# A change to a kernel

A Trainium2 kernel in raw Bass. Each change is traced through the code before it is run; then its result is given, and at the end why.

## The inputs

From the reference program:

~~~python
kernel_name = 'mk_adj_preln_d4_adj_r2_4ffe2e'
~~~

The reference program's inputs, by name, type and shape:

~~~text
x: float32 [1354, 256]
adj: float32 [1354, 1354]
L0_gnn_weight: float32 [256, 256]
L0_gnn_learnable_diag_1: float32 [256]
L0_gnn_bias: float32 [256]
L1_gnn_W_sa: float32 [256, 256]
L1_gnn_a_sa: float32 [1, 512]
L1_gnn_W_gcnb: float32 [256, 256]
L1_gnn_b_gcnb: float32 [256]
L1_gnn_Wa: float32 [1, 512]
L1_gnn_ba: float32 [1]
L1_gnn_Wb: float32 [1, 512]
L1_gnn_bb: float32 [1]
L2_gnn_W1: float32 [256, 64]
L2_gnn_W2: float32 [64, 64]
L2_gnn_W3: float32 [256, 64]
L2_gnn_U1: float32 [2, 256, 256]
L2_gnn_U2: float32 [2, 256, 256]
L2_gnn_U3: float32 [2, 256, 256]
L2_gnn_gamma: float32 [256]
L2_gnn_beta: float32 [256]
L3_gnn_W: float32 [256, 256]
L3_gnn_b: float32 [256]
~~~

## The kernel

This version passes the check below. Parts that the changes do not touch are left out, as marked.

~~~python
from contextlib import ExitStack
import concourse.bass as bass
from concourse import mybir
P = 128
ALU = mybir.AluOpType
ACT = mybir.ActivationFunctionType
F32 = mybir.dt.float32
BF16 = mybir.dt.bfloat16
F16 = mybir.dt.float16
I32 = mybir.dt.int32
U32 = mybir.dt.uint32
AX_X = mybir.AxisListType.X
BANK = 512
LN_EPS = 1e-5
SOFT_EPS = 1e-5
SLOPE = 0.01
# ... lines 17 to 22 stand in the diff
CLIP_LO, CLIP_HI = 0.04, 0.9
HUGE = 1e30
def gnn_stack(nc, x, adj, w0, diag1, bias0, w_sa, a_sa, w_gcnb, b_gcnb, wa, ba, wb, bb,
              w1, w2, w3, u1, u2, u3, gamma, beta, w_l3, b_l3, out):
    N, D = x.shape
    NT = -(-N // P)
    TAIL = N - (NT - 1) * P
    C = D // P
    A = w1.shape[1]
    GROUPS = [range(g, min(g + 4, NT)) for g in range(0, NT, 4)]
    SLICES = [(s, min(BANK, N - s)) for s in range(0, N, BANK)]
    LEAST = (1.0 - P_NUC) / N * 0.999
    def rows(t):
        return P if t < NT - 1 else TAIL
    def width(group):
        return sum(rows(t) for t in group)
    with ExitStack() as ctx:
        def sb(name, shape, dt=F32):
            return ctx.enter_context(nc.sbuf_tensor(name, shape, dt))
        def sem(name):
            return ctx.enter_context(nc.semaphore(name))
        ctx.enter_context(nc.allow_non_contiguous_dma(reason="weight columns, a few hundred words"))
        adjT = sb("adjT", [P, NT, N])
        probs = sb("probs", [P, NT, N])
        wide = sb("wide", [P, 5672])
        xres = sb("xres", [P, NT, D])
        h = sb("h", [P, NT, D])
        y = sb("y", [P, NT, D])
        hT = sb("hT", [P, C, N])
        gT = sb("gT", [P, 2 * NT * P])
        wb1 = sb("wb1", [P, C, 2 * D])
        wb2 = sb("wb2", [P, C, 2 * D + 5])
        rowv = sb("rowv", [P, 3, D])
        part = sb("part", [P, 2, D])
# ... lines 57 to 63 stand in the diff
        sq32 = sb("sq32", [P, 2, 32])
        flag = sb("flag", [1, 8])
        flag_i = sb("flag_i", [1, 2], I32)
        gates = sb("gates", [P, NT, 2])
        gpre = sb("gpre", [P, NT, 3])
        ps = ctx.enter_context(nc.psum_tensor("ps", [P, 8, BANK], F32))
        psf = ps[:].rearrange("p b n -> p (b n)")
        x2_dram = nc.dram_tensor("x2_rows", (N, D), F32).ap()
        v0 = wide[:, 0:NT * (D + 2)].rearrange("p (t n) -> p t n", n=D + 2)
        hh1 = wide[:, NT * (D + 2):NT * (2 * D + 3)].rearrange("p (t n) -> p t n", n=D + 1)
        fb = wide[:, 0:NT * 2 * D].rearrange("p (t n) -> p t n", n=2 * D)
        x3 = wide[:, 0:NT * D].rearrange("p (t n) -> p t n", n=D)
        scratch = xres[:].rearrange("p t n -> p (t n)")
        masked = scratch[:, 0:N]
        qT = scratch[0:A, 0:N]
        tie = scratch[:, N:N + N // 2].bitcast(BF16)
        order = scratch[:, N + N // 2:2 * N].bitcast(F16)
# ... lines 81 to 84 left out
        pT = gT[:].rearrange("p (s t n) -> p s t n", s=2, t=NT)
        yflat = y[:].rearrange("p t n -> p (t n)")
        wsaT = yflat[:, 0:C * D].rearrange("p (c n) -> p c n", c=C)
        w_left = yflat[:, C * D:C * D + C * P].rearrange("p (c n) -> p c n", c=C)
# ... lines 89 to 95 stand in the diff
        lo_mhi, hi_mlo, probe_mass, verdicts, chosen, gaps = map(pair, "lo hi probe reached s1 w1".split())
        x_in = sem("x_in")
        adj_in = [sem(f"adj_in{t}") for t in range(NT)]
        l0_in = sem("l0_in")
# ... lines 100 to 110 left out
        ones_set = sem("ones_set")
        stats_set = sem("stats_set")
        scale_ready = sem("scale_ready")
        std_ready = sem("std_ready")
        rstd_ready = sem("rstd_ready")
        h_ready = sem("h_ready")
        rows_turned = sem("rows_turned")
        hT_ready = sem("hT_ready")
        adj_turned = sem("adj_turned")
        adjT_ready = sem("adjT_ready")
        wd_ready = sem("wd_ready")
        hw_made = sem("hw_made")
        hw_taken = sem("hw_taken")
        v_made = sem("v_made")
        v_taken = sem("v_taken")
# ... lines 126 to 128 left out
        wsa_turned = sem("wsa_turned")
        wsaT_ready = sem("wsaT_ready")
# ... lines 131 to 147 left out
        mix_ready = sem("mix_ready")
        sig_ready = sem("sig_ready")
# ... lines 150 to 159 left out
        part_ready = sem("part_ready")
        part_added = sem("part_added")
        masked_ready = sem("masked_ready")
        p_turned = sem("p_turned")
        pT_ready = sem("pT_ready")
        ax_made = sem("ax_made")
        ax_taken = sem("ax_taken")
        ax_added = sem("ax_added")
        xa_turned = sem("xa_turned")
        xaT_ready = sem("xaT_ready")
        xu_made = sem("xu_made")
        xu_taken = sem("xu_taken")
        sfb_made = sem("sfb_made")
        w3_turned = sem("w3_turned")
        w3T_ready = sem("w3T_ready")
        x2_biased = sem("x2_biased")
        norm_ready = sem("norm_ready")
# ... lines 177 to 180 left out
        l3_taken = sem("l3_taken")
        d_ready = sem("d_ready")
        dnode_ready = sem("dnode_ready")
        out_ready = sem("out_ready")
# ... lines 185 to 190 stand in the diff
                self.eng, self.own, self.counts, self.base = eng, own, {}, None
            def link(self, ins):
                n = self.counts[self.own] = self.counts.get(self.own, 0) + 1
                ins.then_inc(self.own, 1)
                self.eng.wait_ge(self.own, n if self.base is None else self.base + n)
            def tell(self, ins, other):
                n = self.counts[other] = self.counts.get(other, 0) + 1
                ins.then_inc(other, 1)
                self.eng.wait_ge(other, n)
        adj_rows = [adj[t * P:t * P + rows(t), :] for t in range(NT)]
        def row_tiles(dram):
            full = (NT - 1) * P
# ... lines 203 to 209 left out
        def _(sp):
            xm, xt = row_tiles(x)
            sp.dma_start(xres[:, 0:NT - 1, :], xm).then_inc(x_in, 16)
            sp.dma_start(xres[0:TAIL, NT - 1, :], xt).then_inc(x_in, 16)
            for t in range(NT):
                sp.dma_start(probs[0:rows(t), t, :], adj_rows[t]).then_inc(adj_in[t], 16)
            sp.wait_ge(v_taken, NT)
            for k, u in enumerate((u1, u2)):
                sp.dma_start(wb1[:, :, k * D:(k + 1) * D], chunks(u[0])).then_inc(u12_in, 16)
# ... lines 219 to 221 left out
            for t in range(NT):
                sp.wait_ge(x2_ready, t + 1)
                sp.dma_start(x2_dram[t * P:t * P + rows(t), :], xres[0:rows(t), t, :]).then_inc(x2_out, 16)
            sp.wait_ge(gu_made, 2 * NT)
            for s in range(STEPS):
                sp.dma_start(wb1[:, :, s * D:(s + 1) * D], chunks(u3[s])).then_inc(u3_in, 16)
# ... lines 228 to 231 left out
            sp.wait_ge(sfb_made, NT)
            sp.wait_ge(x2_out, 16 * NT)
            xm, xt = row_tiles(x2_dram)
            sp.dma_start(x3[:, 0:NT - 1, :], xm).then_inc(x2_in, 16)
            sp.dma_start(x3[0:TAIL, NT - 1, :], xt).then_inc(x2_in, 16)
            for t in range(NT):
                sp.wait_ge(out_ready, t + 1)
                sp.dma_start(out[t * P:t * P + rows(t), :], xres[0:rows(t), t, :]).then_inc(y_out, 16)
            sp.wait_ge(y_out, 16 * NT)
        @block.gpsimd
        def _(pool):
            ch = Chain(pool, pool_step)
            ch.link(nc.gpsimd.memset(ident[:], 0.0))
            ch.tell(nc.gpsimd.affine_select(out=ident[:], in_=ident[:], compare_op=ALU.not_equal, fill=1.0,
                                            base=0, pattern=[[-1, P]], channel_multiplier=1), ident_ready)
# ... lines 247 to 249 left out
            pool.wait_ge(h_ready, NT)
# ... lines 251 to 254 left out
            def add_part(n, t):
                r = rows(t)
                pool.wait_ge(part_ready, n + 1)
# ... lines 258 to 279 left out
        def _(pe):
            def bank(b, r, n, at=0):
                return ps[0:r, b, at:at + n]
            def product(dst, pairs):
                for k, (lhsT, rhs) in enumerate(pairs):
                    last = pe.matmul(dst, lhsT, rhs, start=(k == 0), stop=(k == len(pairs) - 1))
                return last
            def turn_rows(k):
                for g, group in enumerate(GROUPS):
                    pe.wait_ge(h_ready, NT * k + group[-1] + 1)
                    for c in range(C):
                        for q, t in enumerate(group):
                            r = rows(t)
                            last = pe.transpose(bank(g * C + c, P, r, q * P), h[0:r, t, c * P:(c + 1) * P],
                                                ident[0:r, 0:r])
                        last.then_inc(rows_turned, 1)
            def adj_pairs(it, rhs, lhs=adjT, n=None):
                r = rows(it)
# ... lines 298 to 303 stand in the diff
                for jt in range(NT):
                    if jt == 0:
# ... lines 306 to 312 stand in the diff
                        r = rows(t)
                        last = pe.transpose(bank(ring[n % 8], rows(jt), r, q * P),
                                            probs[0:r, t, jt * P:jt * P + rows(jt)], ident[0:r, 0:r])
                    last.then_inc(adj_turned, 1)
                    n += 1
            pe.wait_ge(adjT_ready, n)
            pe.wait_ge(l1_in, 16 * 11)
            for e in range(C):
# ... lines 321 to 336 stand in the diff
                               [(wsaT[:, e, c * P:(c + 1) * P], cols[:, 2 * e:2 * e + 2]) for e in range(C)])
            last.then_inc(wlr_made, 1)
            pe.wait_ge(v_taken, NT)
            pe.wait_ge(hw_taken, NT)
            pe.wait_ge(wlr_ready, 1)
            pe.wait_ge(ones_set, 2)
            for it in range(NT):
                if it >= 8:
                    pe.wait_ge(l0_taken, it - 7)
                product(bank(it % 8, rows(it), D + 1), adj_pairs(it, v0, n=D + 1)).then_inc(l0_made, 1)
            pe.wait_ge(l0_taken, NT)
            turn_rows(1)
            pe.wait_ge(hT_ready, 12)
            for k, (s, w) in enumerate(SLICES):
                last = product(bank(5 + k, P, w), [(w_left[:, c, :], hT[:, c, s:s + w]) for c in range(C)])
            last.then_inc(left_made, 1)
            for t in range(NT):
                r, b = rows(t), 2 * (t % 2)
                hs = [hT[:, c, t * P:t * P + r] for c in range(C)]
                if t >= 2:
                    pe.wait_ge(xg_taken, t - 1)
                product(bank(b + 1, r, D + 5), [(hs[c], wb2[:, c, D:2 * D + 5]) for c in range(C)]).then_inc(xg_made, 1)
                if t >= 2:
                    pe.wait_ge(hh_taken, t - 1)
                product(bank(b, r, D), [(hs[c], wb2[:, c, 0:D]) for c in range(C)]).then_inc(hh_made, 1)
# ... lines 362 to 364 left out
            for it in range(NT):
                if it >= 8:
                    pe.wait_ge(xb_taken, it - 7)
                product(bank(it % 8, rows(it), D + 2), adj_pairs(it, v0, n=D + 2)).then_inc(xb_made, 1)
            pe.wait_ge(xb_taken, NT)
            pe.wait_ge(attn_ready, NT)
            for it in range(NT):
                if it >= 8:
                    pe.wait_ge(mix_ready, it - 7)
                product(bank(it % 8, rows(it), D + 1), adj_pairs(it, hh1, lhs=probs, n=D + 1)).then_inc(xa_made, 1)
            def logits(step):
                def project(w, src, b0):
                    for k, (s, n) in enumerate(SLICES):
                        product(bank(b0 + k, A, n),
                                [(w[:, c, :], src[:, c, s:s + n]) for c in range(C)]).then_inc(qk_made, 1)
                project(w13[:, :, 0:A], hT, 0)
                project(w13[:, :, A:2 * A], hT, 3)
                pe.wait_ge(qk_taken, 9 * step + 3)
                for k, (s, n) in enumerate(SLICES):
                    product(bank(k, A, n), [(w2s[:], qT[:, s:s + n])]).then_inc(qk_made, 1)
                pe.wait_ge(qk_taken, 9 * step + 9)
                for it in range(NT):
                    if it >= 2:
                        pe.wait_ge(exp_ready, NT * step + it - 1)
                    for k, (s, n) in enumerate(SLICES):
                        last = product(bank(4 * (it % 2) + k, rows(it), n),
                                       [(qwT[:, it * P:it * P + rows(it)], kT[:, s:s + n])])
                    last.then_inc(logits_made, 1)
                pe.wait_ge(exp_ready, NT * (step + 1))
            def weights_times(step):
                for t in range(NT):
                    r = rows(t)
                    m = step * NT + t
                    pe.wait_ge(masked_ready, m + 1)
# ... lines 399 to 439 left out
            for t in range(NT):
                r = rows(t)
                for k, w in enumerate((wb1, wb2)):
                    job = 2 * t + k
                    if t >= 2:
                        pe.wait_ge((part_ready, gu_taken)[k], t - 1)
# ... lines 446 to 452 left out
            for t in range(NT):
                r = rows(t)
                if t >= 4:
                    pe.wait_ge(xu_taken, t - 3)
                product(bank(t % 4, r, 2 * D),
                        [(hT[:, c, t * P:t * P + r], wb1[:, c, :]) for c in range(C)]).then_inc(xu_made, 1)
            pe.wait_ge(w3_in, 16)
            for e in range(C):
                for c in range(C):
                    last = pe.transpose(bank(4, P, P, c * D + e * P), wl3[:, e, c * P:(c + 1) * P], ident[:])
            last.then_inc(w3_turned, 1)
            pe.wait_ge(xu_taken, NT)
            pe.wait_ge(w3T_ready, 1)
            for it in range(NT):
                r = rows(it)
                if it >= 4:
                    pe.wait_ge(part_ready, 2 * NT + 2 * (it - 3))
                product(bank(it % 4, r, 2 * D), adj_pairs(it, fb, n=2 * D) +
                        [(ident[0:r, 0:r], fb[0:r, it, :])]).then_inc(sfb_made, 1)
            pe.wait_ge(part_ready, 4 * NT)
            weights_times(1)
            pe.wait_ge(ax_added, NT)
            turn_rows(3)
            pe.wait_ge(hT_ready, 24)
# ... lines 477 to 490 left out
        def _(act):
            ch = Chain(act, act_step)
            act.dma_start(wb1[:, :, 0:D], chunks(w0)).then_inc(l0_in, 16)
            act.dma_start(cols[:, 6:6 + C], diag1.rearrange("(c p) -> p c", p=P)).then_inc(l0_in, 16)
# ... lines 495 to 503 left out
                              a_sa[0, s * D:(s + 1) * D].rearrange("(c p) -> p c", p=P)).then_inc(l1_in, 16)
            act.dma_start(rowv[:, 1, :], bcast(b_gcnb)).then_inc(l1_in, 16)
            act.dma_start(cols[:, 8:9], bcast(ba)).then_inc(l1_in, 16)
            act.dma_start(cols[:, 9:10], bcast(bb)).then_inc(l1_in, 16)
# ... lines 508 to 525 stand in the diff
                w = width(group)
                for jt in range(NT):
                    r = rows(jt)
                    act.wait_ge(adj_turned, n + 1)
# ... lines 530 to 542 stand in the diff
                if k < len(SLICES) - 1:
                    ch.link(ins)
                else:
                    ch.tell(ins, left_ready)
# ... lines 547 to 551 left out
            for t in range(NT):
                r = rows(t)
                ch.tell(nc.scalar.activation(probs[0:r, t, :], left[0:r, :], ACT.Identity,
                                             bias=gpre[0:r, t, 2:3]), score_ready)
            for t in range(NT):
                r = rows(t)
                act.wait_ge(leaky_ready, t + 1)
# ... lines 559 to 570 stand in the diff
                    b = 4 * (t % 2) * BANK
                    act.wait_ge(nmax_ready, NT * step + t + 1)
# ... lines 573 to 578 stand in the diff
                if n >= 2:
                    act.wait_ge(part_added, n - 1)
                ins = nc.scalar.activation(part[0:r, n % 2, :], src, ACT.Copy, scale=scale)
                parts[0] += 1
                return ins
            def turned_weights(step, t):
                r = rows(t)
                m = step * NT + t
                for g, group in enumerate(GROUPS):
                    job = 3 * m + g
                    act.wait_ge(p_turned, job + 1)
                    if m >= 2 and g == 0:
                        act.wait_ge(ax_made, m - 1)
                    full = [jt for jt in group if rows(jt) == P]
                    k = len(full)
                    src = ps[:, job % 6, 0:k * P].rearrange("p (q n) -> p q n", n=P)[:, :, 0:r]
                    ins = nc.scalar.copy(pT[:, m % 2, group[0]:group[0] + k, 0:r], src)
                    if k == len(group):
                        ch.tell(ins, pT_ready)
                    else:
                        ch.link(ins)
                        jt = group[-1]
# ... lines 601 to 606 stand in the diff
                    ch.tell(nc.scalar.copy(sxT[:, c, s:s + n], ps[:, 3 * c + k, 0:n]), sx_taken)
            for t in range(NT):
                r = rows(t)
                dr, dc = S["rinv"][0:r, t:t + 1], S["cinv"][0:r, t:t + 1]
# ... lines 611 to 618 left out
            for t in range(NT):
                r = rows(t)
                turned_weights(0, t)
                act.wait_ge(ax_made, t + 1)
                if t >= 2:
                    act.wait_ge(xa_turned, t - 1)
                ch.tell(nc.scalar.activation(xa_row[0:r, t % 2, :], ps[0:r, 6, 0:D], ACT.Copy,
                                             scale=S["kinv"][0:r, t:t + 1]), ax_taken)
                act.wait_ge(xa_turned, t + 1)
# ... lines 628 to 665 stand in the diff
            V = nc.vector
            ch.link(V.memset(stat[:], 1.0))
            ch.link(V.memset(top8[:], 1.0))
            ch.link(V.memset(gates[:], 0.0))
            ch.link(V.memset(gpre[:], 0.0))
            ch.link(V.memset(cols[:, 10:11], LN_EPS))
            ch.link(V.memset(sq32[:], 0.0))
            def stats_of(src, t):
# ... lines 674 to 688 stand in the diff
                    for c in range(C):
                        dve.wait_ge(rows_turned, 6 * k + g * C + c + 1)
                        ch.tell(V.tensor_copy(hT[:, c, g * BANK:g * BANK + w], ps[:, g * C + c, 0:w]), hT_ready)
# ... lines 692 to 698 stand in the diff
                ins = V.tensor_scalar(wb1[:, c, D:2 * D], wb1[:, c, 0:D], cols[:, 6 + c:7 + c], None, ALU.mult)
                if c < C - 1:
                    ch.link(ins)
# ... lines 702 to 715 stand in the diff
                ch.link(V.tensor_scalar(w_left[:, c, :], w_left[:, c, :], ps[:, 7, 2 * c:2 * c + 1], None, ALU.mult))
                ins = V.tensor_copy(wb2[:, c, 2 * D + 4:2 * D + 5], ps[:, 7, 2 * c + 1:2 * c + 2])
                if c < C - 1:
# ... lines 719 to 721 left out
            for t in range(NT):
                r = rows(t)
                dve.wait_ge(l0_made, t + 1)
# ... lines 725 to 731 stand in the diff
            ch.link(V.tensor_tensor(S["cinv"], S["cinv"], S["col2"], ALU.add))
            ch.link(V.tensor_scalar(S["cinv"], S["cinv"], 1.0, 1e-12, ALU.add, ALU.max))
            ch.link(V.reciprocal(S["cinv"], S["cinv"]))
            ch.link(V.tensor_scalar(S["dinv"], S["rowsum"], 1.0, None, ALU.add))
# ... lines 736 to 744 left out
            for t in range(NT):
                row = probs[0:rows(t), t, :]
# ... lines 747 to 772 left out
            def residual(t):
                r = rows(t)
                dve.wait_ge(sig_ready, t + 1)
                ch.tell(V.tensor_tensor(xres[0:r, t, :], xres[0:r, t, :], y[0:r, t, :], ALU.add), x2_ready)
                stats_of(xres[0:r, t, :], t)
            for t in range(NT + 1):
                if t < NT:
# ... lines 780 to 786 stand in the diff
                for k in range(9):
                    s, n = SLICES[k % 3]
                    dst = (qT, kT, qwT)[k // 3]
                    b = k if k < 6 else k - 6
                    dve.wait_ge(qk_made, 9 * step + k + 1)
                    ch.tell(V.tensor_copy(dst[:, s:s + n], ps[0:A, b, 0:n]), qk_taken)
            def maxima(step):
                for t in range(NT):
                    r = rows(t)
                    b = 4 * (t % 2) * BANK
                    dve.wait_ge(logits_made, NT * step + t + 1)
                    ch.tell(V.tensor_reduce(S["nmax"][0:r, t:t + 1], psf[0:r, b:b + N], AX_X, ALU.max, negate=True),
                            nmax_ready)
            def mass_above(c, limit, mass):
                for t in range(NT):
                    r = rows(t)
# ... lines 803 to 810 stand in the diff
                c.link(V.tensor_tensor(lo_mhi, lo_mhi, chosen, ALU.max))
                c.link(V.scalar_tensor_tensor(chosen, verdicts, HUGE, probe_mass, ALU.mult, ALU.max))
                c.link(V.tensor_tensor(hi_mlo, hi_mlo, chosen, ALU.min))
            def midpoint(c):
                c.link(V.tensor_tensor(S["w1"], S["hi"], S["lo"], ALU.subtract))
                c.link(V.scalar_tensor_tensor(S["probe"], S["w1"], 0.5, S["lo"], ALU.mult, ALU.add))
            def interpolate(c):
                c.link(V.tensor_tensor(gaps, hi_mlo, lo_mhi, ALU.subtract))
                c.link(V.scalar_tensor_tensor(S["f1"], S["lo"], AHEAD, S["mlo"], ALU.mult, ALU.add))
                c.link(V.tensor_tensor(S["f1"], S["f1"], S["goal"], ALU.subtract))
                c.link(V.reciprocal(S["f2"], S["w2"]))
                c.link(V.tensor_tensor(S["f1"], S["f1"], S["f2"], ALU.mult))
                c.link(V.tensor_scalar(S["f1"], S["f1"], CLIP_LO, CLIP_HI, ALU.max, ALU.min))
                c.link(V.tensor_tensor(S["f1"], S["f1"], S["w1"], ALU.mult))
                c.link(V.tensor_tensor(S["probe"], S["lo"], S["f1"], ALU.add))
            def threshold(c):
                for t in range(NT):
                    r = rows(t)
                    c.link(V.scalar_tensor_tensor(masked[0:r, :], probs[0:r, t, :], S["hi"][0:r, t:t + 1],
                                                  probs[0:r, t, :], ALU.is_lt, ALU.mult))
                    c.link(V.max(top8[0:r, 0, t, :], masked[0:r, :]))
                vals, sums = top8[:, 0, :, :], top8[:, 1, :, :]
                c.link(V.tensor_tensor(sums[:, :, 0], vals[:, :, 0], S["mhi"], ALU.add))
                for k in range(1, 8):
# ... lines 835 to 840 stand in the diff
                t8 = S["tstar"].unsqueeze(2).broadcast_to([P, NT, 8])
                c.link(V.tensor_tensor(sums, vals, t8, ALU.is_gt))
                c.link(V.tensor_tensor(sums, sums, vals, ALU.mult))
                c.link(V.tensor_reduce(S["above"], sums, AX_X, ALU.add))
                c.link(V.tensor_tensor(S["above"], S["above"], S["mhi"], ALU.add))
                c.link(V.tensor_tensor(S["allow"], S["goal"], S["above"], ALU.subtract))
# ... lines 847 to 854 stand in the diff
                ch.link(V.tensor_copy(S["mlo"], S["zsum"]))
# ... lines 856 to 910 stand in the diff
            search(1)
# ... lines 912 to 926 stand in the diff
                dve.wait_ge(norm_ready, t + 1)
                ch.link(V.tensor_tensor(y[0:r, t, :], y[0:r, t, :], rowv[0:r, 0, :], ALU.mult))
# ... lines 929 to 935 stand in the diff
                r = rows(t)
                dve.wait_ge(v3_made, t + 1)
                ch.tell(V.tensor_scalar(y[0:r, t, :], ps[0:r, t % 8, 0:D], S["dnode"][0:r, t:t + 1], None,
# ... lines 939 to 964 left out
~~~

## The check

Each version is built for the chip and then run in the instruction-level simulator with its race detector on. The run must end, and the outputs must be finite and agree with the reference within bounds. A version can fail by a data race, a semaphore race, a deadlock, NaN or inf, wrong values, a read of memory that it has not written, or a refusal by the build. The simulator fills memory that was never written with NaN and refuses most reads of bytes that still belong to an earlier tile. The race detector takes semaphore waits and drains, with what follows from them, as order. Queue order serves between TensorE's matmuls and transposes, except in the row-tile case below; on another engine it does not order a compute instruction's write after an earlier compute instruction's read, whatever the distance. It also counts as data races, when nothing orders them, two engines on one PSUM bank and 32-partition quadrant, reads included; two matmuls from different row tiles of one tiling mode into one bank and quadrant; and two Pool instructions in which different Q7 cores both read or both write the same 16 partitions, the cores being counted from each operand's start partition. A wait on an engine's compute instruction covers its earlier compute instructions. Most reads of SBUF or PSUM bytes last written under another tensor's name are refused, padding included.

## Change 1, to the kernel above

~~~diff
--- before.py
+++ after.py
@@ -17,6 +17,8 @@
 P_NUC = 0.9
 STEPS = 2
 PAIRS = (1, 5)
+SHARED = 3
+BELOW = 1.0 - 2.0 ** -24
 FULL_PROBES = 40
 FIRST_PROBE = 12.0
 AHEAD = 6.0
@@ -57,7 +59,8 @@
         w13 = sb("w13", [P, C, 2 * A])
         w2s = sb("w2s", [A, A])
         ident = sb("ident", [P, P])
-        stat = sb("stat", [P, 37, NT])
+        waste = sb("waste", [P, N], BF16)
+        stat = sb("stat", [P, 42, NT])
         bn6 = sb("bn6", [P, 6])
         top8 = sb("top8", [P, 2, NT, 8])
         cols = sb("cols", [P, 16])
@@ -89,7 +92,8 @@
         xa_row = wb2[:, 0, 0:2 * D].rearrange("p (s n) -> p s n", s=2)
         wl3 = wb2[:, 1, 0:2 * D].rearrange("p (s n) -> p s n", s=2)
         names = ("mean var std rstd shift rowsum col0 col1 col2 rinv cinv dnode zsum nmax goal least "
-                 "lo mhi hi mlo probe mass reached missed s1 s2 w1 w2 f1 f2 tstar allow kept kinv above open dinv").split()
+                 "lo mhi hi mlo probe mass reached missed s1 s2 w1 w2 f1 f2 tstar allow kept kinv above open dinv "
+                 "spred ssum ssign scount partial").split()
         S = {n: stat[:, i, :] for i, n in enumerate(names)}
         def pair(first):
             return stat[:, names.index(first):names.index(first) + 2, :]
@@ -185,6 +189,10 @@
         dve_step = sem("dve_step")
         act_step = sem("act_step")
         pool_step = sem("pool_step")
+        probe_ready = sem("probe_ready")
+        share_ready = sem("share_ready")
+        keep_step = [sem(f"keep_step{s}") for s in range(2)]
+        verify_step = [sem(f"verify_step{s}") for s in range(STEPS)]
         full_step = [sem(f"full_step{s}") for s in range(STEPS)]
         class Chain:
             def __init__(self, eng, own):
@@ -298,6 +306,17 @@
                 return [(lhs[0:rows(jt), jt, it * P:it * P + r], rhs[0:rows(jt), jt, 0:n]) for jt in range(NT)]
             pe.wait_ge(ident_ready, 1)
             turn_rows(0)
+            pe.wait_ge(wd_ready, 1)
+            pe.wait_ge(hT_ready, 6)
+            for t in range(NT):
+                r, b = rows(t), 2 * (t % 3)
+                hs = [hT[:, c, t * P:t * P + r] for c in range(C)]
+                if t >= 3:
+                    pe.wait_ge(hw_taken, t - 2)
+                product(bank(b, r, D), [(hs[c], wb1[:, c, 0:D]) for c in range(C)]).then_inc(hw_made, 1)
+                if t >= 3:
+                    pe.wait_ge(v_taken, t - 2)
+                product(bank(b + 1, r, D), [(hs[c], wb1[:, c, D:2 * D]) for c in range(C)]).then_inc(v_made, 1)
             ring = [6, 7, 0, 1, 2, 3, 4, 5]
             n = 0
             for group in GROUPS:
@@ -306,7 +325,8 @@
                         for t in group:
                             pe.wait_ge(adj_in[t], 16)
                     if n == 2:
-                        pe.wait_ge(hT_ready, 6)
+                        pe.wait_ge(hw_taken, NT)
+                        pe.wait_ge(v_taken, NT)
                     if n >= 8:
                         pe.wait_ge(adjT_ready, n - 7)
                     for q, t in enumerate(group):
@@ -321,16 +341,6 @@
                 for c in range(C):
                     last = pe.transpose(bank(6, P, P, e * D + c * P), wb2[:, c, e * P:(e + 1) * P], ident[:])
             last.then_inc(wsa_turned, 1)
-            pe.wait_ge(wd_ready, 1)
-            for t in range(NT):
-                r, b = rows(t), 2 * (t % 3)
-                hs = [hT[:, c, t * P:t * P + r] for c in range(C)]
-                if t >= 3:
-                    pe.wait_ge(hw_taken, t - 2)
-                product(bank(b, r, D), [(hs[c], wb1[:, c, 0:D]) for c in range(C)]).then_inc(hw_made, 1)
-                if t >= 3:
-                    pe.wait_ge(v_taken, t - 2)
-                product(bank(b + 1, r, D), [(hs[c], wb1[:, c, D:2 * D]) for c in range(C)]).then_inc(v_made, 1)
             pe.wait_ge(wsaT_ready, 1)
             for c in range(C):
                 last = product(bank(7, P, 2, 2 * c),
@@ -508,18 +518,24 @@
             act.dma_start(w13[:, :, 0:A], chunks(w1)).then_inc(l2_in, 16)
             act.dma_start(w13[:, :, A:2 * A], chunks(w3)).then_inc(l2_in, 16)
             act.dma_start(w2s[:], w2).then_inc(l2_in, 16)
-            def root(k):
-                act.wait_ge(scale_ready, k + 1)
-                ch.tell(nc.scalar.activation(S["std"], S["var"], ACT.Sqrt, bias=cols[:, 10:11]), std_ready)
-            def norm_rows(k, src):
-                act.wait_ge(rstd_ready, k + 1)
-                for t in range(NT):
+            def norm_rows(k, g, dst, src, func, done):
+                n, group = len(GROUPS) * k + g, GROUPS[g]
+                some = slice(group[0], group[-1] + 1)
+                act.wait_ge(scale_ready, n + 1)
+                ch.tell(nc.scalar.activation(S["std"][:, some], S["var"][:, some], ACT.Sqrt, bias=cols[:, 10:11]),
+                        std_ready)
+                act.wait_ge(rstd_ready, n + 1)
+                for t in group:
                     r = rows(t)
-                    ch.tell(nc.scalar.activation(h[0:r, t, :], src[0:r, t, :], ACT.Relu,
-                                                 bias=S["shift"][0:r, t:t + 1], scale=S["rstd"][0:r, t:t + 1]),
-                            h_ready)
-            root(0)
-            norm_rows(0, xres)
+                    ch.tell(nc.scalar.activation(dst[0:r, t, :], src[0:r, t, :], func,
+                                                 bias=S["shift"][0:r, t:t + 1], scale=S["rstd"][0:r, t:t + 1]), done)
+            for g in range(len(GROUPS)):
+                norm_rows(0, g, h, xres, ACT.Relu, h_ready)
+            act.wait_ge(ones_set, 1)
+            for t in range(NT):
+                r = rows(t)
+                act.wait_ge(v_made, t + 1)
+                ch.tell(nc.scalar.copy(v0[0:r, t, 0:D], ps[0:r, 2 * (t % 3) + 1, 0:D]), v_taken)
             ring = [6, 7, 0, 1, 2, 3, 4, 5]
             n = 0
             for g, group in enumerate(GROUPS):
@@ -530,13 +546,8 @@
                     ch.tell(nc.scalar.activation(adjT[0:r, jt, g * BANK:g * BANK + w], ps[0:r, ring[n % 8], 0:w],
                                                  ACT.Copy, accum_out=S[f"col{g}"][0:r, jt:jt + 1]), adjT_ready)
                     n += 1
-            act.wait_ge(ones_set, 1)
-            for t in range(NT):
-                r = rows(t)
-                act.wait_ge(v_made, t + 1)
-                ch.tell(nc.scalar.copy(v0[0:r, t, 0:D], ps[0:r, 2 * (t % 3) + 1, 0:D]), v_taken)
-            root(1)
-            norm_rows(1, xres)
+            for g in range(len(GROUPS)):
+                norm_rows(1, g, h, xres, ACT.Relu, h_ready)
             act.wait_ge(left_made, 1)
             for k, (s, w) in enumerate(SLICES):
                 ins = nc.scalar.copy(left[:, s:s + w], ps[:, 5 + k, 0:w])
@@ -559,12 +570,12 @@
                 ch.tell(nc.scalar.activation(probs[0:r, t, :], probs[0:r, t, :], ACT.Exp, scale=-1.0), exp1_ready)
             act.wait_ge(gates_pre, 1)
             ch.tell(nc.scalar.activation(gates[:], gates[:], ACT.Sigmoid), gates_ready)
-            for t in range(NT):
-                r = rows(t)
-                act.wait_ge(mix_ready, t + 1)
-                ch.tell(nc.scalar.activation(y[0:r, t, :], y[0:r, t, :], ACT.Sigmoid), sig_ready)
-            root(2)
-            norm_rows(2, xres)
+            for g, group in enumerate(GROUPS):
+                for t in group:
+                    r = rows(t)
+                    act.wait_ge(mix_ready, t + 1)
+                    ch.tell(nc.scalar.activation(y[0:r, t, :], y[0:r, t, :], ACT.Sigmoid), sig_ready)
+                norm_rows(2, g, h, xres, ACT.Relu, h_ready)
             def softmax_rows(step):
                 for t in range(NT):
                     r = rows(t)
@@ -573,6 +584,19 @@
                     ch.tell(nc.scalar.activation(probs[0:r, t, :], psf[0:r, b:b + N], ACT.Exp,
                                                  bias=S["nmax"][0:r, t:t + 1],
                                                  accum_out=S["zsum"][0:r, t:t + 1]), exp_ready)
+            def share_mass(n):
+                act.wait_ge(probe_ready, n + 1)
+                for t in range(NT - SHARED, NT):
+                    r = rows(t)
+                    limit = S["spred"][0:r, t:t + 1]
+                    ch.link(nc.scalar.activation(waste[0:r, :], probs[0:r, t, :], ACT.Relu, bias=limit,
+                                                 accum_out=S["ssum"][0:r, t:t + 1]))
+                    ins = nc.scalar.activation(waste[0:r, :], probs[0:r, t, :], ACT.Sign, bias=limit,
+                                               accum_out=S["ssign"][0:r, t:t + 1])
+                    if t < NT - 1:
+                        ch.link(ins)
+                    else:
+                        ch.tell(ins, share_ready)
             parts = [0]
             def part_out(src, scale, r):
                 n = parts[0]
@@ -601,6 +625,8 @@
                         ch.tell(nc.scalar.copy(pT[0:rows(jt), m % 2, jt, 0:r],
                                                ps[0:rows(jt), job % 6, k * P:k * P + r]), pT_ready)
             softmax_rows(0)
+            for k in range(1 + 2 * PAIRS[0]):
+                share_mass(k)
             for c in range(C):
                 for k, (s, n) in enumerate(SLICES):
                     act.wait_ge(sx_made, 3 * c + k + 1)
@@ -628,38 +654,38 @@
                 ch.tell(nc.scalar.copy(hT[:, :, t * P:t * P + r],
                                        ps[:, 7, 0:C * P].rearrange("p (c n) -> p c n", c=C)[:, :, 0:r]), xaT_ready)
             softmax_rows(1)
-            for t in range(NT):
-                r = rows(t)
-                act.wait_ge(xu_made, t + 1)
-                ch.tell(part_out(ps[0:r, t % 4, 0:D], 1.0, r), part_ready)
-                ch.tell(nc.scalar.copy(h[0:r, t, :], ps[0:r, t % 4, D:2 * D]), xu_taken)
-            act.wait_ge(w3_turned, 1)
-            act.wait_ge(xu_made, NT)
-            ch.tell(nc.scalar.copy(wb1[:, :, 0:D], ps[:, 4, :].rearrange("p (c n) -> p c n", c=C)), w3T_ready)
-            for t in range(NT):
-                r = rows(t)
-                dr, dc = S["rinv"][0:r, t:t + 1], S["cinv"][0:r, t:t + 1]
-                act.wait_ge(sfb_made, t + 1)
-                ch.tell(part_out(ps[0:r, t % 4, 0:D], dr, r), part_ready)
-                ch.tell(part_out(ps[0:r, t % 4, D:2 * D], dc, r), part_ready)
+            probes = 1 + 2 * PAIRS[1]
+            xu_probes, sfb_from = 2, 3
+            def spread(k, first, last):
+                if not first <= k <= last:
+                    return range(0)
+                n = last - first + 1
+                return range(NT * (k - first) // n, NT * (k - first + 1) // n)
+            for k in range(probes):
+                share_mass(1 + 2 * PAIRS[0] + k)
+                for t in spread(k, 0, xu_probes - 1):
+                    r = rows(t)
+                    act.wait_ge(xu_made, t + 1)
+                    ch.tell(part_out(ps[0:r, t % 4, 0:D], 1.0, r), part_ready)
+                    ch.tell(nc.scalar.copy(h[0:r, t, :], ps[0:r, t % 4, D:2 * D]), xu_taken)
+                if k == xu_probes:
+                    act.wait_ge(w3_turned, 1)
+                    ch.tell(nc.scalar.copy(wb1[:, :, 0:D], ps[:, 4, :].rearrange("p (c n) -> p c n", c=C)),
+                            w3T_ready)
+                for t in spread(k, sfb_from, probes - 1):
+                    r = rows(t)
+                    dr, dc = S["rinv"][0:r, t:t + 1], S["cinv"][0:r, t:t + 1]
+                    act.wait_ge(sfb_made, t + 1)
+                    ch.tell(part_out(ps[0:r, t % 4, 0:D], dr, r), part_ready)
+                    ch.tell(part_out(ps[0:r, t % 4, D:2 * D], dc, r), part_ready)
             for t in range(NT):
                 turned_weights(1, t)
-            root(3)
-            act.wait_ge(rstd_ready, 4)
-            for t in range(NT):
-                r = rows(t)
-                ch.tell(nc.scalar.activation(y[0:r, t, :], y[0:r, t, :], ACT.Identity,
-                                             bias=S["shift"][0:r, t:t + 1], scale=S["rstd"][0:r, t:t + 1]),
-                        norm_ready)
+            for g in range(len(GROUPS)):
+                norm_rows(3, g, y, y, ACT.Identity, norm_ready)
             act.wait_ge(d_ready, 1)
             ch.tell(nc.scalar.activation(S["dnode"], S["dinv"], ACT.Sqrt), dnode_ready)
-            root(4)
-            act.wait_ge(rstd_ready, 5)
-            for t in range(NT):
-                r = rows(t)
-                ch.tell(nc.scalar.activation(h[0:r, t, :], x3[0:r, t, :], ACT.Relu,
-                                             bias=S["shift"][0:r, t:t + 1], scale=S["rstd"][0:r, t:t + 1]),
-                        h_ready)
+            for g in range(len(GROUPS)):
+                norm_rows(4, g, h, x3, ACT.Relu, h_ready)
         @block.vector
         def _(dve):
             ch = Chain(dve, dve_step)
@@ -674,15 +700,16 @@
                 r = rows(t)
                 ch.link(V.bn_stats(bn6[0:r, :], src))
                 aggr = V.bn_aggr(stat[0:r, 0:2, t], bn6[0:r, :])
-                if t < NT - 1:
+                group = next(g for g in GROUPS if t in g)
+                if t < group[-1]:
                     ch.link(aggr)
-                else:
-                    ch.tell(aggr, scale_ready)
-            def scales(k):
-                dve.wait_ge(std_ready, k + 1)
-                ch.link(V.reciprocal(S["rstd"], S["std"]))
-                ch.tell(V.scalar_tensor_tensor(S["shift"], S["mean"], -1.0, S["rstd"], ALU.mult, ALU.mult),
-                        rstd_ready)
+                    return
+                ch.tell(aggr, scale_ready)
+                some = slice(group[0], t + 1)
+                dve.wait_ge(std_ready, ch.counts[scale_ready])
+                ch.link(V.reciprocal(S["rstd"][:, some], S["std"][:, some]))
+                ch.tell(V.scalar_tensor_tensor(S["shift"][:, some], S["mean"][:, some], -1.0, S["rstd"][:, some],
+                                               ALU.mult, ALU.mult), rstd_ready)
             def take_turned(k):
                 for g, group in enumerate(GROUPS):
                     w = width(group)
@@ -692,7 +719,6 @@
             dve.wait_ge(x_in, 32)
             for t in range(NT):
                 stats_of(xres[0:rows(t), t, :], t)
-            scales(0)
             dve.wait_ge(l0_in, 16 * 3)
             ch.link(V.tensor_scalar(cols[:, 6:6 + C], cols[:, 6:6 + C], 1.0, None, ALU.add))
             for c in range(C):
@@ -702,14 +728,14 @@
                 else:
                     ch.tell(ins, wd_ready)
             take_turned(0)
-            dve.wait_ge(wsa_turned, 1)
-            ch.tell(V.tensor_copy(wsaT, ps[:, 6, :].rearrange("p (c n) -> p c n", c=C)), wsaT_ready)
             for t in range(NT):
                 r = rows(t)
                 dve.wait_ge(hw_made, t + 1)
                 dve.wait_ge(bias_added, t + 1)
                 ch.tell(V.tensor_tensor(xres[0:r, t, :], xres[0:r, t, :], ps[0:r, 2 * (t % 3), 0:D], ALU.add),
                         hw_taken)
+            dve.wait_ge(wsa_turned, 1)
+            ch.tell(V.tensor_copy(wsaT, ps[:, 6, :].rearrange("p (c n) -> p c n", c=C)), wsaT_ready)
             dve.wait_ge(wlr_made, 1)
             for c in range(C):
                 ch.link(V.memset(w_left[:, c, :], 1.0))
@@ -725,7 +751,6 @@
                 ch.link(V.tensor_tensor(xres[0:r, t, :], xres[0:r, t, :], ps[0:r, t % 8, 0:D], ALU.subtract))
                 ch.tell(V.tensor_copy(S["rowsum"][0:r, t:t + 1], ps[0:r, t % 8, D:D + 1]), l0_taken)
                 stats_of(xres[0:r, t, :], t)
-            scales(1)
             ch.link(V.tensor_scalar(S["rinv"], S["rowsum"], 1.0, 1e-12, ALU.add, ALU.max))
             ch.link(V.reciprocal(S["rinv"], S["rinv"]))
             ch.link(V.tensor_tensor(S["cinv"], S["col0"], S["col1"], ALU.add))
@@ -780,7 +805,6 @@
                     mix(t)
                 if t >= 1:
                     residual(t - 1)
-            scales(2)
             take_turned(2)
             dve.wait_ge(x2_out, 16 * NT)
             def project_out(step):
@@ -803,8 +827,25 @@
                     c.link(V.scalar_tensor_tensor(masked[0:r, :], probs[0:r, t, :], limit[0:r, t:t + 1],
                                                   probs[0:r, t, :], ALU.is_ge, ALU.mult,
                                                   accum_out=mass[0:r, t:t + 1]))
-            def narrow(c):
-                mass_above(c, S["probe"], S["mass"])
+            def mass_shared(c, n):
+                theirs = slice(NT - SHARED, NT)
+                V.tensor_scalar(S["spred"][:, theirs], S["probe"][:, theirs], -BELOW, None, ALU.mult).then_inc(
+                    probe_ready, 1)
+                dve.wait_ge(probe_ready, n + 1)
+                for t in range(NT - SHARED):
+                    c.link(V.scalar_tensor_tensor(masked, probs[:, t, :], S["probe"][:, t:t + 1], probs[:, t, :],
+                                                  ALU.is_ge, ALU.mult, accum_out=S["mass"][:, t:t + 1]))
+                dve.wait_ge(share_ready, n + 1)
+                c.link(V.tensor_scalar(S["scount"][:, theirs], S["ssign"][:, theirs], 0.5, N / 2, ALU.mult, ALU.add))
+                c.link(V.tensor_tensor(S["scount"][:, theirs], S["scount"][:, theirs], S["spred"][:, theirs],
+                                       ALU.mult))
+                c.link(V.tensor_tensor(S["mass"][:, theirs], S["ssum"][:, theirs], S["scount"][:, theirs],
+                                       ALU.subtract))
+            def narrow(c, shared=None):
+                if shared is None:
+                    mass_above(c, S["probe"], S["mass"])
+                else:
+                    mass_shared(c, shared)
                 c.link(V.tensor_tensor(S["reached"], S["mass"], S["goal"], ALU.is_ge))
                 c.link(V.tensor_tensor(S["missed"], S["mass"], S["goal"], ALU.is_lt))
                 c.link(V.tensor_tensor(chosen, probe_mass, verdicts, ALU.mult))
@@ -835,6 +876,7 @@
                     c.link(V.tensor_tensor(sums[:, :, k], sums[:, :, k - 1], vals[:, :, k], ALU.add))
                 goal8 = S["goal"].unsqueeze(2).broadcast_to([P, NT, 8])
                 c.link(V.tensor_tensor(sums, sums, goal8, ALU.is_ge))
+                c.link(V.tensor_scalar(S["open"], sums[:, :, 7], 0.5, None, ALU.is_lt))
                 c.link(V.tensor_tensor(sums, sums, vals, ALU.mult))
                 c.link(V.tensor_reduce(S["tstar"], sums, AX_X, ALU.max))
                 c.link(V.tensor_tensor(S["tstar"], S["tstar"], vals[:, :, 7], ALU.max))
@@ -847,8 +889,13 @@
                 c.link(V.reciprocal(S["f1"], S["tstar"]))
                 c.link(V.tensor_tensor(S["allow"], S["allow"], S["f1"], ALU.mult))
                 c.link(V.tensor_scalar(S["allow"], S["allow"], 1.0, None, ALU.add))
+                c.link(V.tensor_tensor(sums, vals, t8, ALU.is_equal))
+                c.link(V.tensor_reduce(S["f1"], sums, AX_X, ALU.add))
+                c.link(V.scalar_tensor_tensor(S["f2"], S["f1"], 0.25, S["allow"], ALU.add, ALU.is_ge))
+                c.link(V.scalar_tensor_tensor(S["f2"], S["f1"], 1.5, S["f2"], ALU.is_gt, ALU.mult))
+                c.link(V.tensor_tensor(S["partial"], S["f2"], sums[:, :, 7], ALU.max))
             PROBE = NT + 6
-            PAIR = 2 * PROBE + 2 + 8
+            PAIR = 2 * (PROBE - SHARED + 3) + 2 + 8
             def search(step):
                 ch.link(V.tensor_scalar(S["goal"], S["zsum"], P_NUC, None, ALU.mult))
                 ch.link(V.tensor_scalar(S["lo"], S["zsum"], LEAST, None, ALU.mult))
@@ -856,55 +903,81 @@
                 ch.link(V.memset(S["hi"], 1.5))
                 ch.link(V.memset(S["mhi"], 0.0))
                 ch.link(V.tensor_scalar(S["probe"], S["lo"], FIRST_PROBE, 0.75, ALU.mult, ALU.min))
-                narrow(ch)
+                first = sum(1 + 2 * n for n in PAIRS[:step])
+                narrow(ch, first)
                 base = ch.counts[dve_step]
                 with dve.Fori(0, PAIRS[step]) as i:
                     ch.counts[dve_step] = 0
                     ch.base = i * PAIR + base
                     midpoint(ch)
-                    narrow(ch)
+                    narrow(ch, i * 2 + (first + 1))
                     interpolate(ch)
-                    narrow(ch)
+                    narrow(ch, i * 2 + (first + 2))
                     assert ch.counts[dve_step] == PAIR
                 ch.base = None
                 ch.counts[dve_step] = base + PAIR * PAIRS[step]
                 threshold(ch)
-                mass_above(ch, S["tstar"], S["mass"])
-                ch.link(V.tensor_tensor(S["open"], S["mass"], S["goal"], ALU.is_lt))
-                ch.link(V.tensor_reduce(sq32[:, 0, 0:1], S["open"], AX_X, ALU.max))
-                ch.link(V.transpose(sq32[:, 1, :], sq32[:, 0, :]))
-                ch.link(V.tensor_reduce(cols[:, 12:13], sq32[:, 1, :], AX_X, ALU.max))
+                with dve.If(any_row(ch, S["open"]) > 0):
+                    verify = Chain(dve, verify_step[step])
+                    mass_above(verify, S["tstar"], S["mass"])
+                    verify.link(V.tensor_tensor(S["missed"], S["mass"], S["goal"], ALU.is_lt))
+                    verify.link(V.tensor_tensor(S["open"], S["open"], S["missed"], ALU.mult))
+                    with dve.If(any_row(verify, S["open"]) > 0):
+                        full = Chain(dve, full_step[step])
+                        with dve.Fori(0, FULL_PROBES) as i:
+                            full.base = i * (PROBE + 2)
+                            full.counts[full_step[step]] = 0
+                            midpoint(full)
+                            narrow(full)
+                        full.base = None
+                        full.counts[full_step[step]] = FULL_PROBES * (PROBE + 2)
+                        threshold(full)
+            def any_row(c, col):
+                c.link(V.tensor_reduce(sq32[:, 0, 0:1], col, AX_X, ALU.max))
+                c.link(V.transpose(sq32[:, 1, :], sq32[:, 0, :]))
+                c.link(V.tensor_reduce(cols[:, 12:13], sq32[:, 1, :], AX_X, ALU.max))
                 for q in range(4):
-                    ch.link(V.tensor_copy(flag[:, q:q + 1], cols[32 * q:32 * q + 1, 12:13]))
-                ch.link(V.tensor_reduce(flag[:, 4:5], flag[:, 0:4], AX_X, ALU.max))
-                ch.link(V.tensor_copy(flag_i[:, 0:1], flag[:, 4:5]))
-                any_open = dve.value_load(flag_i[0:1, 0:1], min_val=0, max_val=1)
-                with dve.If(any_open > 0):
-                    full = Chain(dve, full_step[step])
-                    with dve.Fori(0, FULL_PROBES) as i:
-                        full.base = i * (PROBE + 2)
-                        midpoint(full)
-                        narrow(full)
-                    full.base = None
-                    full.counts[full_step[step]] = FULL_PROBES * (PROBE + 2)
-                    threshold(full)
-            def keep(step, t):
+                    c.link(V.tensor_copy(flag[:, q:q + 1], cols[32 * q:32 * q + 1, 12:13]))
+                c.link(V.tensor_reduce(flag[:, 4:5], flag[:, 0:4], AX_X, ALU.max))
+                c.link(V.tensor_copy(flag_i[:, 0:1], flag[:, 4:5]))
+                return dve.value_load(flag_i[0:1, 0:1], min_val=0, max_val=1)
+            def keep(c, t):
                 r = rows(t)
                 row, ts = probs[0:r, t, :], S["tstar"][0:r, t:t + 1]
-                ch.link(V.scalar_tensor_tensor(masked[0:r, :], row, ts, row, ALU.is_gt, ALU.mult))
-                ch.link(V.tensor_scalar(tie[0:r, :], row, ts, None, ALU.is_equal))
-                ch.link(V.tensor_tensor_scan(order[0:r, :], tie[0:r, :], tie[0:r, :], 0.0, ALU.add, ALU.max))
-                ch.link(V.scalar_tensor_tensor(tie[0:r, :], order[0:r, :], S["allow"][0:r, t:t + 1], tie[0:r, :],
-                                               ALU.is_lt, ALU.mult))
-                ch.link(V.scalar_tensor_tensor(row, tie[0:r, :], ts, masked[0:r, :], ALU.mult, ALU.add,
-                                               accum_out=S["kept"][0:r, t:t + 1]))
-                ch.tell(V.reciprocal(S["kinv"][0:r, t:t + 1], S["kept"][0:r, t:t + 1]), masked_ready)
+                c.link(V.scalar_tensor_tensor(masked[0:r, :], row, ts, row, ALU.is_gt, ALU.mult))
+                c.link(V.tensor_scalar(tie[0:r, :], row, ts, None, ALU.is_equal))
+                c.link(V.tensor_tensor_scan(order[0:r, :], tie[0:r, :], tie[0:r, :], 0.0, ALU.add, ALU.max))
+                c.link(V.scalar_tensor_tensor(tie[0:r, :], order[0:r, :], S["allow"][0:r, t:t + 1], tie[0:r, :],
+                                              ALU.is_lt, ALU.mult))
+                c.link(V.scalar_tensor_tensor(row, tie[0:r, :], ts, masked[0:r, :], ALU.mult, ALU.add,
+                                              accum_out=S["kept"][0:r, t:t + 1]))
+                c.tell(V.reciprocal(S["kinv"][0:r, t:t + 1], S["kept"][0:r, t:t + 1]), masked_ready)
+            def keep_whole(c, t):
+                r = rows(t)
+                row = probs[0:r, t, :]
+                c.link(V.scalar_tensor_tensor(row, row, S["tstar"][0:r, t:t + 1], row, ALU.is_ge, ALU.mult,
+                                              accum_out=S["kept"][0:r, t:t + 1]))
+                c.tell(V.reciprocal(S["kinv"][0:r, t:t + 1], S["kept"][0:r, t:t + 1]), masked_ready)
+            def add_attended(t):
+                r = rows(t)
+                dve.wait_ge(ax_made, NT + t + 1)
+                row = y[0:r, t, :]
+                ch.tell(V.scalar_tensor_tensor(row, ps[0:r, 6, 0:D], S["kinv"][0:r, t:t + 1], row,
+                                               ALU.mult, ALU.add), ax_added)
+                stats_of(row, t)
             project_out(0)
             maxima(0)
             dve.wait_ge(exp_ready, NT)
             search(0)
-            for t in range(NT):
-                keep(0, t)
+            with dve.If(any_row(ch, S["partial"]) > 0):
+                some = Chain(dve, keep_step[0])
+                for t in range(NT):
+                    keep(some, t)
+            with dve.Else():
+                whole = Chain(dve, keep_step[1])
+                for t in range(NT):
+                    keep_whole(whole, t)
+            ch.counts[masked_ready] = NT
             project_out(1)
             maxima(1)
             dve.wait_ge(exp_ready, 2 * NT)
@@ -912,15 +985,9 @@
             dve.wait_ge(part_added, 4 * NT)
             for t in range(NT + 1):
                 if t < NT:
-                    keep(1, t)
+                    keep(ch, t)
                 if t >= 1:
-                    r = rows(t - 1)
-                    dve.wait_ge(ax_made, NT + t)
-                    row = y[0:r, t - 1, :]
-                    ch.tell(V.scalar_tensor_tensor(row, ps[0:r, 6, 0:D], S["kinv"][0:r, t - 1:t], row,
-                                                   ALU.mult, ALU.add), ax_added)
-                    stats_of(row, t - 1)
-            scales(3)
+                    add_attended(t - 1)
             dve.wait_ge(vec_in, 48)
             for t in range(NT):
                 r = rows(t)
@@ -929,7 +996,6 @@
                 dve.wait_ge(x2_biased, t + 1)
                 ch.link(V.tensor_tensor(x3[0:r, t, :], x3[0:r, t, :], y[0:r, t, :], ALU.add))
                 stats_of(x3[0:r, t, :], t)
-            scales(4)
             take_turned(3)
             dve.wait_ge(dnode_ready, 1)
             for t in range(NT):
~~~

### Trace

**Step 1. Hunks in order.**
- Constants: `SHARED`, `BELOW`. SBUF: new `waste` [P, N] BF16; `stat` grows from 37 to 42 columns, and five names are added.
- Semaphores: `probe_ready`, `share_ready`, `keep_step[2]`, `verify_step`.
- TensorE: the hw/v products move ahead of the adj transposes (banks 0-5). At `n == 2` the wait becomes `hw_taken`/`v_taken`.
- ScalarE: `root` and the old `norm_rows` are merged into a per-group `norm_rows(k, g, ...)`. The v copies precede the adjT copies. The sigmoid loop is grouped. `share_mass` is new. The xu and sfb evacuations are spread over the probes.
- VectorE: `stats_of` handles the scales per group, and the `scales(k)` calls are removed. The wsaT copy moves after hw_taken.
- VectorE search: `mass_shared`, `open` from the top-8 sums, `partial`, nested Ifs, `any_row`, `keep`/`keep_whole`, `add_attended`.

**Step 2. Sizes.** `wide` has 5672 columns and holds `NT * (2 * D + 3)`. `take_turned` waits `6 * k + g * C + c + 1`, so there are 3 groups and C = 2, hence D = 256. That gives NT = 11 (11 * 515 = 5665), and groups 0-3, 4-7, 8-10. The SBUF total is left open here. The names count to 37 + 5 = 42, matching `stat`.

**Step 3. Early TensorE order.** Do the products overwrite hT banks still being read? `turn_rows(0)` fills banks 0-5, and `pe.wait_ge(hT_ready, 6)` stands before the products. At t = 3, bank 0 is reused after `hw_taken` 1 and bank 1 after `v_taken` 1. At t = 10 the banks are 2 and 3, after counts of 8. Adj transposes n = 0 and 1 go to banks 6 and 7; n = 2 goes to bank 0 after both takes reach NT. `wd_ready` comes from VectorE before `take_turned(0)`, and ScalarE copies v before adjT. No cycle appears here. The SP load of wb1 after `v_taken` is covered as well, since each hw product precedes its v product on TensorE.

**Step 4. Per-group scales, k = 0.** VectorE at t = 3 tells `scale_ready` (1), then waits `std_ready` 1. ScalarE runs `norm_rows(0, 0)`: it waits `scale_ready` 1, does the Sqrt and tells `std_ready`; VectorE then writes `rstd` and `shift` and tells `rstd_ready`. Groups 1 and 2 follow with counts 2 and 3. Both engines are at the same place, so this closes. The important new property is that VectorE now blocks in mid-loop, at t = 3, 7 and 10, until ScalarE has reached the matching `norm_rows`. Each of the five uses must be checked for that.

**Step 5. k = 1 and k = 2.** For k = 1, ScalarE has finished its adjT copies and waits in `norm_rows(1, 0)`; the l0 products need only `l0_taken` within 8. That closes. For k = 2, ScalarE does sigmoids 0-3 and then waits `scale_ready` 7. VectorE reaches residual(3) after mix(4), needs `sig_ready` 4, and gets it. That closes as far as printed; the body of `mix` is left out. Might `turn_rows(2)` put group 0 in banks 0 and 1 before mix(8) and mix(9) read them? The lines around that call are left out, so no finding rests on it.

**Step 6. The shared probe.** Links in `mass_shared`: 8 + 3 = 11, then 6, which equals PROBE = 17. PAIR = 2 * (17 - 3 + 3) + 2 + 8 = 44, and the body makes 2 + 17 + 8 + 17 = 44. `n` runs 0, then 1 and 2 for step 0; step 1 starts at `first` = 3 and ends at 13. ScalarE calls `share_mass` 0-2 and 3-13. `spred` is rewritten only after `share_ready` n + 1 and the linked reads, and ScalarE writes `ssum` again only after the next `probe_ready`. The unwritten tail rows of `ssum` and `ssign` hold the 1.0 from `V.memset(stat[:], 1.0)`. In arithmetic, `spred` is minus the float just under the probe, and `ssum - scount * spred` restores the mass up to rounding where no element equals that float.

**Step 7. Conditional blocks.** `any_row` yields 0 or 1 from `open` and `partial`, so `max_val=1` holds. The inner chains have semaphores of their own. Both arms tell `masked_ready` NT times, and `ch.counts[masked_ready] = NT` follows. The sequence is consistent.

**Step 8. ScalarE during search 1.** xu tiles 0-10 are evacuated in probes 0 and 1, w3 at probe 2, and sfb in probes 3-10. TensorE's `xu_taken`, `w3T_ready` and `part_ready` waits are met in that order, while VectorE waits only for `share_ready`. No cycle there.

**Step 9. k = 3, the keep/attend loop.** The VectorE loop is `keep(ch, t)` followed by `add_attended(t - 1)`, and `add_attended` ends with `stats_of(row, t)`. At loop t = 4, keep(4) raises `masked_ready` to 11 + 5 = 16; then `add_attended(3)` runs `stats_of` with t = 3 = `group[-1]`. It tells `scale_ready` 10 and executes `dve.wait_ge(std_ready, ch.counts[scale_ready])`, that is `std_ready` >= 10. Who raises it to 10? Only the Sqrt in `norm_rows(3, 0, y, y, ...)` on ScalarE.

ScalarE's order before that is `for t in range(NT): turned_weights(1, t)`, all eleven tiles. `turned_weights(1, 5)` has m = 16 and waits `p_turned` >= 49. TensorE makes those transposes in `weights_times(1)` at t = 5, after `pe.wait_ge(masked_ready, m + 1)`, which is 17. `masked_ready` 17 is told by `keep(ch, 5)` on VectorE, at loop t = 5, behind the `std_ready` wait.

**Step 10. Does anything break the cycle?** VectorE waits for ScalarE's Sqrt, ScalarE for TensorE's transposes of tile 5, and TensorE for VectorE's keep of tile 5. Each wait is in the engine's own instruction stream and none can be passed. `std_ready` stands at 9 from k = 0, 1 and 2. The older form waited once, in `scales(3)`, after the whole loop, when all of keep had been issued; that call is removed. The cycle is independent of data and timing.

**Step 11. k = 4.** ScalarE reaches `norm_rows(4, 0)` only after all of k = 3 and dnode, and VectorE reaches the x3 stats likewise. `d_ready` and its place lie in left-out lines. No further weight is put on it.

**Step 12. Weighing.** The early reorder, the shared probe and the conditional blocks close as far as printed; the SBUF total stays open, and so does `turn_rows(2)`, on unseen lines. The three-engine cycle in the second attention's keep loop is certain on every schedule. The forecast is a hang there, with VectorE waiting `std_ready` 10, ScalarE `p_turned` 49 and TensorE `masked_ready` 17.

Verdict before the run: it deadlocks (chance of passing: 3 in 100).

### Result

The version deadlocked.

~~~text
DeadlockException: Deadlock detected!
simulate(): machine quiescent with 13 timeline(s) still parked — deadlock:
  Core 0: ACT waits for PE, PE waits for DVE, DVE waits for ACT.
  The program has branches, so an instruction said to be still to come may never run.
  Core 0: ACT is stuck at I-3565 (EventSemaphore, just before kernel.py:619): p_turned (Sem176) is 48 and must be >= 49. PE I-2031 (Matmult, kernel.py:414) would add 1, but comes 4 instructions after I-2027, where PE is stuck; 17 more instructions would add to it.
  Core 0: PE is stuck at I-2027 (EventSemaphore, just before kernel.py:414): masked_ready (Sem175) is 16 and must be >= 17. DVE I-5987 (Reciprocal, kernel.py:954) would add 1,
~~~

## Trying a fix

Step 9 found it: ACT's `p_turned` 48 short of 49 and PE's `masked_ready` 16 short of 17 are its numbers; the cut message omits DVE's semaphore. ScalarE must run `norm_rows(3, g, ...)` between `turned_weights(1, t)` calls, which keeps VectorE's per-group scales.

~~~diff
--- before.py
+++ after.py
@@ -681,6 +681,7 @@
             for t in range(NT):
                 turned_weights(1, t)
-            for g in range(len(GROUPS)):
-                norm_rows(3, g, y, y, ACT.Identity, norm_ready)
+                for g, group in enumerate(GROUPS):
+                    if t == min(group[-1] + 1, NT - 1):
+                        norm_rows(3, g, y, y, ACT.Identity, norm_ready)
             act.wait_ge(d_ready, 1)
             ch.tell(nc.scalar.activation(S["dnode"], S["dinv"], ACT.Sqrt), dnode_ready)
~~~

Groups 0, 1 and 2 are scaled after turned tiles 4, 8 and 10, matching `keep(ch, t)` before `add_attended(t - 1)`. The stalled run already passed turned tile 4, and the semaphore counts keep their order. The in-place write of `y` follows `rstd_ready`. What remains is a fault the hang hid: early `h` writes in the fifth norm. Chance of passing: 80 in 100.

The patched version passed the check.

The run confirms that the cycle is gone and that no later fault fails the check; the patched version was not run on a chip. The patch cures the fault and keeps the per-group scales. In ScalarE's stream `turned_weights(1, 5)` now stands behind the first group's norm, and `turned_weights(1, 9)` behind the second's. The forecast's worry produced no report. The try's "must" is too strong, since VectorE is another place to mend: take the scales after the keep loop, which gives up their early start.

## Why change 1 failed

The rule comes from the code: a wait holds back everything behind it on its engine, so a reply must not stand behind work that needs what the waiting engine does next. Before the change, VectorE waited for this norm's `std_ready` once, in `scales(3)`, after every keep, so all eleven tiles could be turned first. A chip would hang too: the Trainium skill's page on debugging hangs names an unsatisfiable set of semaphore waits as a usual cause (not run).

The trace in hindsight. The forecast was right. Steps 9 and 10 decided it. Recounted: 3 * 16 + 1 = 49, 11 + 5 = 16, and three norms of three groups give 9. One clause is false, and nothing rests on it: step 11 says that VectorE reaches the x3 stats after all of k = 3 and dnode "likewise", but its x3 loop waits `norm_ready` tile by tile, and its `dve.wait_ge(dnode_ready, 1)` stands after `take_turned(3)`. Step 9 placed TensorE's transposes behind `masked_ready` although part of `weights_times` is left out; the message confirms it. Step 2 left the SBUF total open: the version was built and ran, so it fits. Step 5's doubt on `turn_rows(2)` and step 11's on `d_ready` rested on left-out lines. The patched version leaves both places as they were and passed, so neither fails the check.

To carry over. When one late wait is split into waits inside a producer loop, check for each that the answering engine issues its reply before any work that needs the producer's later trips.
